# A change to a kernel

A Trainium2 kernel in Tile for eight cores. Each change is traced through the code before it is run; then its result is given, and at the end why.

## The inputs

From the reference program:

~~~python
kernel_name = 'mk_prb_d1_jaxref_r4_cb0548'
~~~

The reference program's inputs, by name, type and shape, before any split over the cores:

~~~text
L0_attn_hidden_states: bfloat16 [2, 4096, 256]
L0_attn_W_in: bfloat16 [256, 1288]
L0_attn_conv_w: bfloat16 [768, 4]
L0_attn_conv_b: bfloat16 [768]
L0_attn_dt_bias: bfloat16 [8]
L0_attn_A_log: bfloat16 [8]
L0_attn_D: bfloat16 [8]
L0_attn_rms_w: bfloat16 [512]
L0_attn_W_out: bfloat16 [512, 256]
L0_attn_ln_g: bfloat16 [256]
L0_attn_ln_b: bfloat16 [256]
L0_ffn_weight: bfloat16 [256, 256]
L0_ffn_aux_weight1: bfloat16 [256, 256]
L0_ffn_aux_weight2: bfloat16 [256, 256]
L0_ffn_bias: bfloat16 [256]
~~~

## The kernel

This version passes the check below. Parts that the changes do not touch are left out, as marked.

~~~python
import numpy as np
import concourse.bass as bass
from concourse import mybir
from concourse.replica_groups import get_cc_xor_peer_info
F32 = mybir.dt.float32
BF16 = mybir.dt.bfloat16
ACT = mybir.ActivationFunctionType
ALU = mybir.AluOpType
ET = mybir.EngineType
PSUM = bass.MemoryType.PSUM
P = 128
NC = 8
T = P * NC
DM = 256
NH = 8
# ... lines 16 to 18 left out
def bc(ap, axis, n):
    return ap.unsqueeze(axis).to_broadcast(
        list(ap.shape[:axis]) + [n] + list(ap.shape[axis:])
    )
# ... lines 23 to 26 left out
def kernel(tc, ins, outs):
# ... lines 28 to 36 left out
    import contextlib
    with contextlib.ExitStack() as st:
        cp = st.enter_context(tc.sbuf_pool(name="cp", bufs=1))
        wk = st.enter_context(tc.sbuf_pool(name="wk", bufs=2))
        ps_big = st.enter_context(tc.psum_pool(name="ps_big", bufs=3))
        ps_st = st.enter_context(tc.psum_pool(name="ps_st", bufs=2))
        ps_sm = st.enter_context(tc.psum_pool(name="ps_sm", bufs=2))
        ps_ms = st.enter_context(tc.psum_pool(name="ps_ms", bufs=1))
        srecv = cp.tile([P, 3, 528], BF16, name="srecv")
        recv = cp.tile([P, 7, NC, DM], BF16, name="recv")
        nc.vector.memset(srecv[:], 0.0)
        cc = st.enter_context(
            tc.collective(
                replica_groups=[list(range(8))],
                shared_outs=[srecv[:], recv[:]],
                sems=1 + NC,
            )
        )
        pid = nc.sync.partition_id()
        x_sb = cp.tile([P, NC + 1, DM], BF16, name="x_sb")
        nc.vector.memset(x_sb[:, NC, :], 0.0)
        xv = hs[bass.ds(pid * T, T), :].rearrange("(c p) d -> p c d", p=P)
        nc.sync.dma_start(out=x_sb[:, 0:4, :], in_=xv[:, 0:4, :])
        nc.sync.dma_start(out=x_sb[:, 4:8, :], in_=xv[:, 4:8, :])
        hp_ = nc.sync.snap((pid * T + (2 * 4096 - 3)) % (2 * 4096))
        nc.sync.dma_start(out=x_sb[0:3, NC, :], in_=hs[bass.ds(hp_, 3), :])
        hmask = cp.tile([P, 1], F32, name="hmask")
        nc.sync.dma_start(out=hmask[0:3, :], in_=mask_tab[bass.ds(pid, 1), :].to_broadcast([3, 1]))
        alog = cp.tile([P, NH], BF16, name="alog")
        nc.scalar.dma_start(out=alog[:], in_=ins[pfx + "A_log"][:].unsqueeze(0).to_broadcast([P, NH]))
        dtb = cp.tile([P, NH], BF16, name="dtb")
        nc.scalar.dma_start(out=dtb[:], in_=ins[pfx + "dt_bias"][:].unsqueeze(0).to_broadcast([P, NH]))
        convw = cp.tile([P, 6, 2, 4], BF16, name="convw")
        cwv = ins[pfx + "conv_w"][:, :].rearrange("(t b c) k -> c t b k", b=2, c=64)
        for sh in range(2):
            nc.scalar.dma_start(out=convw[64 * sh:64 * sh + 64], in_=cwv)
        convb = cp.tile([P, 2], BF16, name="convb")
        nc.scalar.dma_start(out=convb[:], in_=ins[pfx + "conv_b"][512:768].rearrange("(t p) -> p t", p=P))
        w_sb = cp.tile([P, 2, 1288], BF16, name="w_sb")
        wv = w_in[:, :].rearrange("(k p) n -> p k n", p=P)
        nc.scalar.dma_start(out=w_sb[:, :, 512:1288], in_=wv[:, :, 512:1288])
        cbx = cp.tile([P, 512], BF16, name="cbx")
        nc.vector.memset(cbx[:], 0.0)
        nc.sync.dma_start(out=cbx[0:1, :], in_=ins[pfx + "conv_b"][0:512].unsqueeze(0))
        dsb = cp.tile([P, NH], BF16, name="dsb")
        nc.sync.dma_start(out=dsb[:], in_=ins[pfx + "D"][:].unsqueeze(0).to_broadcast([P, NH]))
        nc.sync.dma_start(out=w_sb[:, :, 0:512], in_=wv[:, :, 0:512])
        ffw = cp.tile([P, 3, 2, DM], BF16, name="ffw")
        for i, nm in enumerate(["L0_ffn_weight", "L0_ffn_aux_weight1", "L0_ffn_aux_weight2"]):
            nc.sync.dma_start(out=ffw[:, i], in_=ins[nm][:, :].rearrange("(k p) n -> p k n", p=P))
        wo_sb = cp.tile([P, 4, DM], BF16, name="wo_sb")
        nc.sync.dma_start(out=wo_sb[:], in_=ins[pfx + "W_out"][:, :].rearrange("(k p) n -> p k n", p=P))
        rmsw = cp.tile([P, 4], BF16, name="rmsw")
        nc.sync.dma_start(out=rmsw[:], in_=ins[pfx + "rms_w"][:].rearrange("(t p) -> p t", p=P))
        g_bc = cp.tile([P, DM], BF16, name="g_bc")
        nc.sync.dma_start(out=g_bc[:], in_=ins[pfx + "ln_g"][:].unsqueeze(0).to_broadcast([P, DM]))
        b_bc = cp.tile([P, DM], BF16, name="b_bc")
        nc.sync.dma_start(out=b_bc[:], in_=ins[pfx + "ln_b"][:].unsqueeze(0).to_broadcast([P, DM]))
        fbias = cp.tile([P, DM], BF16, name="fbias")
        nc.vector.memset(fbias[:], 0.0)
        nc.sync.dma_start(out=fbias[0:1, :], in_=ins["L0_ffn_bias"][:].unsqueeze(0))
        ones = cp.tile([P, P], BF16, name="ones")
        nc.vector.memset(ones[:], 1.0)
        ident = cp.tile([P, P], BF16, name="ident")
        nc.gpsimd.affine_select(out=ident[:], in_=ones[:], pattern=[[-1, P]], compare_op=ALU.is_equal,
                                fill=0.0, base=0, channel_multiplier=1)
        triu = cp.tile([P, P], BF16, name="triu")
        nc.gpsimd.affine_select(out=triu[:], in_=ones[:], pattern=[[1, P]], compare_op=ALU.is_ge,
                                fill=0.0, base=0, channel_multiplier=-1)
        slow = cp.tile([P, P], BF16, name="slow")
        nc.gpsimd.affine_select(out=slow[:], in_=ones[:], pattern=[[-1, P]], compare_op=ALU.is_gt,
                                fill=0.0, base=0, channel_multiplier=1)
        e0 = cp.tile([P, P], BF16, name="e0")
        nc.gpsimd.affine_select(out=e0[:], in_=ones[:], pattern=[[0, P]], compare_op=ALU.is_equal,
                                fill=0.0, base=0, channel_multiplier=1)
        inv512 = cp.tile([P, 1], BF16, name="inv512")
        nc.vector.memset(inv512[:], 1.0 / 512.0)
        epsc = cp.tile([P, 1], F32, name="epsc")
        nc.vector.memset(epsc[:], EPS)
        cdiag = cp.tile([P, 6, 2, 2, 64], BF16, name="cdiag")
        order = [4, 0, 1, 2, 3]
        for ts in (slice(4, 6), slice(0, 2), slice(2, 4)):
            for sh in range(2):
                pr = slice(64 * sh, 64 * sh + 64)
                nc.gpsimd.affine_select(
                    out=cdiag[pr, ts].rearrange("p t b k c -> p (t b k) c"),
                    in_=convw[pr, ts].rearrange("p t b (k two) -> p (t b k) two", two=2)[:, :, sh:sh + 1].to_broadcast([64, 8, 64]),
                    pattern=[[0, 8], [-1, 64]], compare_op=ALU.is_equal, fill=0.0, base=0, channel_multiplier=1)
        dident = cp.tile([P, NH, P], BF16, name="dident")
        warm = ps_ms.tile([P, 512], F32, name="warm", tag="ms")
        wrhs = cp.tile([P, 512], BF16, name="wrhs")
        nc.vector.memset(wrhs[:], 0.0)
# ... lines 129 to 136 stand in the diff
        nbias = cp.tile([P, NC + 1], F32, name="nbias")
        xn = cp.tile([P, NC + 1, DM], BF16, name="xn")
        xnT = cp.tile([P, 2, T], BF16, name="xnT")
        xnTh = cp.tile([P, 2, 4], BF16, name="xnTh")
        def ln_norm(eng, c):
            eng.tensor_scalar(out=xn[:, c, :], in0=x_sb[:, c, :], scalar1=mv[:, c, 0:1],
                              scalar2=rstd[:, c:c + 1], op0=ALU.subtract, op1=ALU.mult)
        def ln_stats(cs):
            for c in cs:
                nc.vector.bn_stats(out=st6[:, c, :], in_=x_sb[:, c, :])
            for c in cs:
                nc.vector.bn_aggr(out=mv[:, c, :], in_=st6[:, c, :])
        def ln_rstd(lo, hi):
            nc.scalar.activation(rstd[:, lo:hi], mv[:, lo:hi, 1], ACT.Ln, bias=epsc[:])
            nc.scalar.activation(rstd[:, lo:hi], rstd[:, lo:hi], ACT.Exp, scale=-0.5)
        def ln_apply(lo):
            hi = lo + 4
            nc.vector.scalar_tensor_tensor(out=nbias[:, lo:hi], in0=mv[:, lo:hi, 0], scalar=-1.0, in1=rstd[:, lo:hi],
                                           op0=ALU.mult, op1=ALU.mult)
            ln_norm(nc.vector, lo)
            ln_norm(nc.vector, lo + 1)
            ln_norm(nc.vector, lo + 3)
            nc.scalar.activation(xn[:, lo + 2, :], x_sb[:, lo + 2, :], ACT.Identity, bias=nbias[:, lo + 2:lo + 3],
                                 scale=rstd[:, lo + 2:lo + 3])
        def xn_transpose(hf):
            for k in range(2):
                pt = ps_sm.tile([P, 512], BF16, name="pt", tag="sm")
                for j in range(4):
                    nc.tensor.transpose(pt[:, j * P:(j + 1) * P], xn[:, hf * 4 + j, k * P:(k + 1) * P], ident[:])
                nc.scalar.copy(xnT[:, k, hf * 512:(hf + 1) * 512], pt[:])
        ln_stats([0, 1, 2, 3])
        ln_rstd(0, 4)
        ln_stats([4, 5])
        ln_apply(0)
        xn_transpose(0)
        ln_stats([6, 7, NC])
        ln_rstd(4, 9)
        nc.vector.tensor_mul(rstd[0:3, NC:NC + 1], rstd[0:3, NC:NC + 1], hmask[0:3, :])
        ln_apply(4)
        ln_norm(nc.vector, NC)
        aexp = cp.tile([P, NH], F32, name="aexp")
        nc.scalar.activation(aexp[:], alog[:], ACT.Exp)
        xn_transpose(1)
        pth = ps_sm.tile([P, 2, 4], BF16, name="pth", tag="sm")
        for k in range(2):
            nc.tensor.transpose(pth[:, k, :], xn[:, NC, k * P:(k + 1) * P], ident[:, 0:4])
        nc.vector.tensor_copy(xnTh[:], pth[:])
        pre = cp.tile([P, 6, T + 4], BF16, name="pre")
        act = cp.tile([P, 2, T], BF16, name="act")
        convbf = cp.tile([P, 2], F32, name="convbf")
        nc.vector.tensor_copy(convbf[:], convb[:])
        def pre_proj(hf, t):
            pp = ps_big.tile([P, 512], F32, name="pp", tag="big")
            for k in range(2):
# ... lines 191 to 197 stand in the diff
                for sh in range(2):
                    nc.sync.dma_start(out=stk[64 * sh:64 * sh + 64, ts, b, j0:j1],
                                      in_=pre[64 * b:64 * b + 64, ts, j0 + sh:j1 + sh])
        def conv(hf, t):
            pc = ps_big.tile([P, 512], F32, name="pc", tag="big")
            for p in range(2):
                for b in range(2):
                    nc.tensor.matmul(pc[64 * b:64 * b + 64, :], lhsT=cdiag[:, t, b, p, :],
                                     rhs=stk[:, t, b, 1 + 2 * p + hf * 512:1 + 2 * p + hf * 512 + 512],
                                     start=(p == 0), stop=(p == 1), skip_group_check=True)
            nc.scalar.activation(act[:, t - 4, hf * 512:(hf + 1) * 512], pc[:], ACT.Silu, bias=convbf[:, t - 4:t - 3])
        php = ps_sm.tile([P, 6, 4], F32, name="php", tag="sm")
        for t in range(6):
            for k in range(2):
# ... lines 212 to 279 stand in the diff
        btok = cp.tile([P, NC, P], BF16, name="btok")
        sl = cp.tile([P, NC - 1, 512], BF16, name="sl")
        def b_tok(hf):
            pb = ps_sm.tile([P, 512], BF16, name="pb", tag="sm")
            for j in range(4):
# ... lines 285 to 291 stand in the diff
                    for p in range(2):
                        nc.tensor.matmul(px[:, t * P + 64 * b:t * P + 64 * b + 64],
                                         lhsT=stk[:, t, b, 1 + 2 * p + c * P:1 + 2 * p + (c + 1) * P],
# ... lines 295 to 305 stand in the diff
                nc.scalar.copy(sl[:, 0, :], pst[:])
                return
            sn = sl[:, c, :] if c < NC - 1 else ssend[:, 0:512]
            sd = wk.tile([P, 512], BF16, name="sd")
            nc.vector.tensor_tensor(out=heads(sd[:]), in0=heads(sl[:, c - 1, :]), in1=per_head(dec[:, c, :]), op=ALU.mult)
# ... lines 311 to 317 stand in the diff
            nc.scalar.activation(zs[:, t, hf * 512:(hf + 1) * 512], pz[:], ACT.Silu)
        fT = cp.tile([P, 2, DM], BF16, name="fT")
        uT = cp.tile([P, 2, DM], BF16, name="uT")
        fw = cp.tile([P, 2, DM], BF16, name="fw")
        def ffn_w(step):
            if step == 0:
                ptw = ps_sm.tile([P, 2, DM], BF16, name="ptw", tag="sm")
# ... lines 325 to 345 stand in the diff
            for j in range(2):
                nc.tensor.matmul(pf[:, j, :], lhsT=e0[:], rhs=fbias[:], start=True, stop=False)
                for k in range(2):
                    nc.tensor.matmul(pf[:, j, :], lhsT=xnT[:, k, (c + j) * P:(c + j + 1) * P], rhs=fw[:, k, :],
                                     start=False, stop=(k == 1))
            th = wk.tile([P, 2, DM], BF16, name="th")
            nc.scalar.activation(th[:], pf[:], ACT.Tanh)
            nc.gpsimd.tensor_tensor(out=tsum[:, c:c + 2], in0=tsum[:, c:c + 2], in1=th[:], op=ALU.add)
        gm = cp.tile([P, NC, P], BF16, name="gm")
        cdec = ecsb
        def g_half(hf):
            pg = ps_sm.tile([P, 4, P], F32, name="pg", tag="sm")
            for j in range(4):
                c = hf * 4 + j
                nc.tensor.matmul(pg[:, j, :], lhsT=act[:, 0, c * P:(c + 1) * P], rhs=act[:, 1, c * P:(c + 1) * P],
                                 start=True, stop=True)
            nc.vector.tensor_tensor(out=gm[:, hf * 4:hf * 4 + 4, :], in0=pg[:], in1=bc(triu[:], 1, 4), op=ALU.mult)
# ... lines 363 to 410 stand in the diff
            for q2 in range(q + 1, 4):
                peer = get_cc_xor_peer_info(arm.logical, q ^ q2, node_id_4=arm.node_id_4)
                cc.remote_dma(srecv[:, q, :], ssend[:], remote_sem=cc.sems[0], pid=peer.peer_pid,
                              routing_id=peer.peer_routing_id, dma_engine_mask=peer.peer_dma_mask)
            inc = 0
            for q2 in range(q):
                peer_l = arm.logical ^ q ^ q2
                inc += bin(get_cc_xor_peer_info(peer_l, q ^ q2, node_id_4=arm.node_id_4).peer_dma_mask).count("1")
            if inc:
                cc.wait_inc(cc.sems[0], inc, acquire=[srecv[:]])
        dAtri = cp.tile([P, NC, NH, P], BF16, name="dAtri")
        def tri(c):
            nc.gpsimd.affine_select(out=dAtri[:, c], in_=bc(dA[:, c, :], 2, P), pattern=[[0, NH], [1, P]],
                                    compare_op=ALU.is_ge, fill=0.0, base=0, channel_multiplier=-1)
        tri(0)
# ... lines 426 to 446 stand in the diff
        sI = pre[:].rearrange("p t j -> p (t j)")[:, 0:NC * 512].rearrange("p (c j) -> p c j", c=NC)
        msum = ps_ms.tile([P, 512], F32, name="msum", tag="ms")
# ... lines 449 to 468 stand in the diff
            nc.vector.tensor_tensor(out=s0, in0=ta[:], in1=srecv[:, 2, 0:512], op=ALU.add)
# ... lines 470 to 478 stand in the diff
                nc.tensor.matmul(o(h), lhsT=heads(xtok[:, c, :])[:, h // 2, :, h % 2], rhs=dident[:, h, :],
                                 start=(h < 2), stop=False, skip_group_check=True)
            for h in range(NH):
                nc.tensor.matmul(o(h), lhsT=heads(xdt[:, c, :])[:, h // 2, :, h % 2], rhs=mm[:, h, :], start=False,
                                 stop=False, skip_group_check=True)
            if c:
                for h in range(NH):
                    nc.tensor.matmul(o(h), lhsT=heads(sl[:, c - 1, :])[:, h // 2, :, h % 2], rhs=cdec[:, c, h, :],
                                     start=False, stop=False, skip_group_check=True)
# ... lines 488 to 497 stand in the diff
            for t in range(4):
# ... lines 499 to 542 stand in the diff
            base = arm.logical - rank
            if rank:
                peer = get_cc_xor_peer_info(arm.logical, rank, node_id_4=arm.node_id_4)
                for c in range(NC):
                    cc.remote_dma(recv[:, rank - 1, c, :], obuf[:, c, :], remote_sem=cc.sems[1 + c], pid=peer.peer_pid,
                                  routing_id=peer.peer_routing_id, dma_engine_mask=peer.peer_dma_mask)
            else:
                inc = sum(
                    bin(get_cc_xor_peer_info(base + r, r, node_id_4=arm.node_id_4).peer_dma_mask).count("1")
                    for r in range(1, 8)
                )
                for c in range(NC):
                    nc.sync.dma_start(out=ov[:, 0, c, :], in_=obuf[:, c, :])
                    cc.wait_inc(cc.sems[1 + c], inc, acquire=[recv[:, :, c, :]])
                    nc.sync.dma_start(out=ov[:, 1:8, c, :], in_=recv[:, :, c, :])
~~~

## The check

Each version is built for the chip and then run in the instruction-level simulator with its race detector on. The run must end, and the outputs must be finite and agree with the reference within bounds. A version can fail by a data race, a semaphore race, a deadlock, NaN or inf, wrong values, a read of memory that it has not written, or a refusal by the build. The simulator fills memory that was never written with NaN and refuses most reads of bytes that still belong to an earlier tile. Tile gives a tile its slot at its first write; tiles of one tag take their slots in the order in which the code first writes them, while other ready work may be reordered; a deadlock over slots is found when the kernel is built.

## Change 1, to the kernel above

~~~diff
--- before.py
+++ after.py
@@ -129,8 +129,7 @@
         for i in range(16):
             nc.tensor.matmul(warm[:], lhsT=ones[:], rhs=wrhs[:], start=True, stop=True)
         nc.scalar.preload_act_table_set("natural_log_exp_and_others")
-        ms1 = st.enter_context(contextlib.ExitStack())
-        ms1.enter_context(tc.manual_schedule(engines={ET.Activation, ET.DVE}))
+        st.enter_context(tc.manual_schedule(engines={ET.Activation, ET.DVE, ET.PE}))
         st6 = cp.tile([P, NC + 1, 6], F32, name="st6")
         mv = cp.tile([P, NC + 1, 2], F32, name="mv")
         rstd = cp.tile([P, NC + 1], F32, name="rstd")
@@ -191,7 +190,10 @@
                 nc.tensor.matmul(pp[:], lhsT=w_sb[:, k, 512 + t * P:512 + (t + 1) * P],
                                  rhs=xnT[:, k, hf * 512:(hf + 1) * 512], start=(k == 0), stop=(k == 1))
             dst = pre[:, t, 4 + hf * 512:4 + (hf + 1) * 512]
-            nc.scalar.copy(dst, pp[:])
+            if hf == 0 and t != 5:
+                nc.scalar.copy(dst, pp[:])
+            else:
+                nc.vector.tensor_copy(dst, pp[:])
         stk = cp.tile([P, 6, 2, T + 4], BF16, name="stk")
         def stack(ts, j0, j1):
             for b in range(2):
@@ -212,68 +214,6 @@
                 nc.tensor.matmul(php[:, t, :], lhsT=w_sb[:, k, 512 + t * P:512 + (t + 1) * P], rhs=xnTh[:, k, :],
                                  start=(k == 0), stop=(k == 1))
         nc.vector.tensor_copy(pre[:, :, 1:4], php[:, :, 0:3])
-        dtp = ps_sm.tile([P, NC, NH], F32, name="dtp", tag="sm")
-        for c in range(NC):
-            for k in range(2):
-                nc.tensor.matmul(dtp[:, c, :], lhsT=xnT[:, k, c * P:(c + 1) * P], rhs=w_sb[:, k, 1280:1288],
-                                 start=(k == 0), stop=(k == 1))
-        pre_proj(0, order[0])
-        pre_proj(0, order[1])
-        dtr = cp.tile([P, NC, NH], F32, name="dtr")
-        nc.vector.tensor_tensor(out=dtr[:], in0=dtp[:], in1=bc(dtb[:], 1, NC), op=ALU.add)
-        dta = cp.tile([P, NC * NH], F32, name="dta")
-        dtf = dtr[:].rearrange("p c h -> p (c h)")
-        nc.vector.scalar_tensor_tensor(out=dta[:], in0=dtf, scalar=-1.0, in1=dtf, op0=ALU.mult, op1=ALU.min)
-        nc.scalar.activation(dta[:], dta[:], ACT.Exp)
-        nc.scalar.activation(dta[:], dta[:], ACT.Ln, bias=1.0)
-        pre_proj(0, order[2])
-        pre_proj(0, order[3])
-        wst = cp.tile([P, 4, 6], F32, name="wst")
-        wmv = cp.tile([P, 4, 2], F32, name="wmv")
-        for t in range(2):
-            nc.vector.bn_stats(out=wst[:, t, :], in_=wo_sb[:, t, :])
-        dt = cp.tile([P, NC, NH], BF16, name="dt")
-        nc.vector.scalar_tensor_tensor(out=dta[:], in0=dtf, scalar=0.0, in1=dta[:], op0=ALU.max, op1=ALU.add)
-        dA = cp.tile([P, NC, NH], BF16, name="dA")
-        nc.vector.scalar_tensor_tensor(out=dA[:], in0=dta[:].rearrange("p (c h) -> p c h", h=NH), scalar=-1.0,
-                                       in1=bc(aexp[:], 1, NC), op0=ALU.mult, op1=ALU.mult)
-        nc.vector.tensor_copy(dt[:].rearrange("p c h -> p (c h)"), dta[:])
-        dAf = dA[:].rearrange("p c h -> p (c h)")
-        cums = ps_sm.tile([P, 5, 64], F32, name="cums", tag="sm")
-        nc.tensor.matmul(cums[:, 0, :], lhsT=slow[:], rhs=dAf, start=True, stop=True)
-        nc.tensor.matmul(cums[:, 1, :], lhsT=ones[:], rhs=dAf, start=True, stop=True)
-        for c in range(NC):
-            nc.tensor.matmul(cums[:, 2, c * NH:64], lhsT=ones[:], rhs=bc(dA[:, c, :], 1, NC - c), start=(c == 0),
-                             stop=(c == NC - 1), skip_group_check=True)
-        for t in range(2, 4):
-            nc.vector.bn_stats(out=wst[:, t, :], in_=wo_sb[:, t, :])
-        for t in range(4):
-            nc.vector.bn_aggr(out=wmv[:, t, :], in_=wst[:, t, :])
-        nc.tensor.matmul(cums[0:64, 3:5, :], lhsT=dAf, rhs=triu[:], start=True, stop=True)
-        decs = cp.tile([P, 3, NC, NH], BF16, name="decs")
-        nc.scalar.activation(decs[:].rearrange("p a c h -> p (a c h)"), cums[:, 0:3, :].rearrange("p a n -> p (a n)"),
-                             ACT.Exp)
-        dec, cumd = decs[:, 1], decs[:, 2]
-        ecs = cp.tile([64, P], BF16, name="ecs")
-        nc.scalar.activation(ecs[:], cums[0:64, 3:5, :].rearrange("p a n -> p (a n)"), ACT.Exp)
-        fdec = cp.tile([P, NC, NH], BF16, name="fdec")
-        nc.vector.tensor_tensor(out=fdec[:].rearrange("p c h -> p (c h)"), in0=decs[:, 0].rearrange("p c h -> p (c h)"),
-                                in1=dta[:], op=ALU.mult)
-        ssend = cp.tile([P, 528], BF16, name="ssend")
-        nc.vector.tensor_copy(ssend[:, 512:528].bitcast(F32), cums[:, 2, 56:64])
-        rmsf = cp.tile([P, 4], F32, name="rmsf")
-        nc.vector.tensor_copy(rmsf[:], rmsw[:])
-        woc = cp.tile([P, 4, DM], BF16, name="woc")
-        for t in range(4):
-            nc.vector.tensor_scalar(out=woc[:, t, :], in0=wo_sb[:, t, :], scalar1=wmv[:, t, 0:1],
-                                    scalar2=rmsf[:, t:t + 1], op0=ALU.subtract, op1=ALU.mult)
-        pre_proj(0, order[4])
-        stack(slice(4, 5), 1, 515)
-        stack(slice(0, 4), 1, 515)
-        ms1.close()
-        st.enter_context(tc.manual_schedule(engines={ET.Activation}))
-        nc.gpsimd.affine_select(out=dident[:], in_=bc(dsb[:], 2, P), pattern=[[0, NH], [-1, P]],
-                                compare_op=ALU.is_equal, fill=0.0, base=0, channel_multiplier=1)
         ecsb = cp.tile([P, NC, NH, P], BF16, name="ecsb")
         xtok = cp.tile([P, NC, 512], BF16, name="xtok")
         xdt = cp.tile([P, NC, 512], BF16, name="xdt")
@@ -285,7 +225,7 @@
                 nc.tensor.transpose(pb[:, j * P:(j + 1) * P], act[:, 0, (hf * 4 + j) * P:(hf * 4 + j + 1) * P], ident[:])
             nc.scalar.copy(btok[:, hf * 4:hf * 4 + 4, :].rearrange("p c n -> p (c n)"), pb[:])
         def conv_x(c):
-            px = ps_st.tile([P, 512], F32, name="px", tag="st")
+            px = ps_big.tile([P, 512], F32, name="px", tag="big")
             nc.tensor.matmul(px[:], lhsT=e0[:], rhs=cbx[:], start=True, stop=False, skip_group_check=True)
             for t in range(4):
                 for b in range(2):
@@ -295,11 +235,14 @@
                                          rhs=cdiag[:, t, b, p, :], start=False, stop=(p == 1), skip_group_check=True)
             nc.scalar.activation(xtok[:, c, :].rearrange("p (t q two) -> p t two q", t=4, two=2),
                                  px[:].rearrange("p (t two q) -> p t two q", t=4, two=2), ACT.Silu)
-        def state_chunk(c):
-            xf = wk.tile([P, 512], BF16, name="xf")
+        xfs = {}
+        def x_scale(c):
+            xf = xfs[c] = wk.tile([P, 512], BF16, name="xf", bufs=3)
             nc.vector.tensor_tensor(out=heads(xf[:]), in0=heads(xtok[:, c, :]), in1=per_head(fdec[:, c, :]), op=ALU.mult)
             nc.gpsimd.tensor_tensor(out=heads(xdt[:, c, :]), in0=heads(xtok[:, c, :]), in1=per_head(dt[:, c, :]),
                                     op=ALU.mult)
+        def state_chunk(c):
+            xf = xfs.pop(c)
             pst = ps_st.tile([P, 512], F32, name="pst", tag="st")
             nc.tensor.matmul(pst[:], lhsT=btok[:, c, :], rhs=xf[:], start=True, stop=True)
             if c == 0:
@@ -311,7 +254,7 @@
             nc.vector.tensor_tensor(out=sn, in0=sd[:], in1=pst[:], op=ALU.add)
         zs = cp.tile([P, 4, T], BF16, name="zs")
         def z_proj(hf, t):
-            pz = ps_big.tile([P, 512], F32, name="pz", tag="big")
+            pz = ps_sm.tile([P, 512], F32, name="pz", tag="sm")
             for k in range(2):
                 nc.tensor.matmul(pz[:], lhsT=w_sb[:, k, t * P:(t + 1) * P], rhs=xnT[:, k, hf * 512:(hf + 1) * 512],
                                  start=(k == 0), stop=(k == 1))
@@ -325,21 +268,21 @@
                 for i in range(2):
                     for j in range(2):
                         nc.tensor.transpose(ptw[:, j, i * P:(i + 1) * P], ffw[:, 0, i, j * P:(j + 1) * P], ident[:])
-                nc.scalar.copy(fT[:], ptw[:])
+                nc.vector.tensor_copy(fT[:], ptw[:])
             elif step == 1:
                 pu = ps_sm.tile([P, 2, DM], F32, name="pu", tag="sm")
                 for e in range(2):
                     for k in range(2):
                         nc.tensor.matmul(pu[:, e, :], lhsT=ffw[:, 1, k, e * P:(e + 1) * P], rhs=fT[:, k, :],
                                          start=(k == 0), stop=(k == 1))
-                nc.scalar.copy(uT[:], pu[:])
+                nc.vector.tensor_copy(uT[:], pu[:])
             else:
                 pu2 = ps_sm.tile([P, 2, DM], F32, name="pu2", tag="sm")
                 for i in range(2):
                     for k in range(2):
                         nc.tensor.matmul(pu2[:, i, :], lhsT=uT[:, k, i * P:(i + 1) * P], rhs=ffw[:, 2, k, :],
                                          start=(k == 0), stop=(k == 1))
-                nc.scalar.copy(fw[:], pu2[:])
+                nc.vector.tensor_copy(fw[:], pu2[:])
         tsum = cp.tile([P, NC, DM], BF16, name="tsum")
         def ffn(c):
             pf = ps_sm.tile([P, 2, DM], F32, name="pf", tag="sm")
@@ -363,48 +306,112 @@
         def c_decay(c):
             nc.vector.tensor_tensor(out=cdec[:, c], in0=ecsb[:, c], in1=bc(act[:, 1, c * P:(c + 1) * P], 1, NH),
                                     op=ALU.mult)
-        for t in order:
-            pre_proj(1, t)
+        dtp = ps_sm.tile([P, NC, NH], F32, name="dtp", tag="sm")
+        for c in range(NC):
+            for k in range(2):
+                nc.tensor.matmul(dtp[:, c, :], lhsT=xnT[:, k, c * P:(c + 1) * P], rhs=w_sb[:, k, 1280:1288],
+                                 start=(k == 0), stop=(k == 1))
+        pre_proj(0, order[0])
+        pre_proj(0, order[1])
+        dtr = cp.tile([P, NC, NH], F32, name="dtr")
+        nc.vector.tensor_tensor(out=dtr[:], in0=dtp[:], in1=bc(dtb[:], 1, NC), op=ALU.add)
+        dta = cp.tile([P, NC * NH], F32, name="dta")
+        dtf = dtr[:].rearrange("p c h -> p (c h)")
+        nc.vector.scalar_tensor_tensor(out=dta[:], in0=dtf, scalar=-1.0, in1=dtf, op0=ALU.mult, op1=ALU.min)
+        nc.scalar.activation(dta[:], dta[:], ACT.Exp)
+        nc.scalar.activation(dta[:], dta[:], ACT.Ln, bias=1.0)
+        pre_proj(0, order[2])
+        pre_proj(0, order[3])
+        wst = cp.tile([P, 4, 6], F32, name="wst")
+        wmv = cp.tile([P, 4, 2], F32, name="wmv")
+        ffn_w(0)
+        dt = cp.tile([P, NC, NH], BF16, name="dt")
+        nc.vector.scalar_tensor_tensor(out=dta[:], in0=dtf, scalar=0.0, in1=dta[:], op0=ALU.max, op1=ALU.add)
+        dA = cp.tile([P, NC, NH], BF16, name="dA")
+        nc.vector.scalar_tensor_tensor(out=dA[:], in0=dta[:].rearrange("p (c h) -> p c h", h=NH), scalar=-1.0,
+                                       in1=bc(aexp[:], 1, NC), op0=ALU.mult, op1=ALU.mult)
+        nc.vector.tensor_copy(dt[:].rearrange("p c h -> p (c h)"), dta[:])
+        dAf = dA[:].rearrange("p c h -> p (c h)")
+        cums = ps_sm.tile([P, 5, 64], F32, name="cums", tag="sm")
+        nc.tensor.matmul(cums[:, 0, :], lhsT=slow[:], rhs=dAf, start=True, stop=True)
+        nc.tensor.matmul(cums[:, 1, :], lhsT=ones[:], rhs=dAf, start=True, stop=True)
+        for c in range(NC):
+            nc.tensor.matmul(cums[:, 2, c * NH:64], lhsT=ones[:], rhs=bc(dA[:, c, :], 1, NC - c), start=(c == 0),
+                             stop=(c == NC - 1), skip_group_check=True)
+        nc.tensor.matmul(cums[0:64, 3:5, :], lhsT=dAf, rhs=triu[:], start=True, stop=True)
+        decs = cp.tile([P, 3, NC, NH], BF16, name="decs")
+        nc.scalar.activation(decs[:].rearrange("p a c h -> p (a c h)"), cums[:, 0:3, :].rearrange("p a n -> p (a n)"),
+                             ACT.Exp)
+        dec, cumd = decs[:, 1], decs[:, 2]
+        ecs = cp.tile([64, P], BF16, name="ecs")
+        nc.scalar.activation(ecs[:], cums[0:64, 3:5, :].rearrange("p a n -> p (a n)"), ACT.Exp)
+        fdec = cp.tile([P, NC, NH], BF16, name="fdec")
+        nc.vector.tensor_tensor(out=fdec[:].rearrange("p c h -> p (c h)"), in0=decs[:, 0].rearrange("p c h -> p (c h)"),
+                                in1=dta[:], op=ALU.mult)
+        ssend = cp.tile([P, 528], BF16, name="ssend")
+        nc.vector.tensor_copy(ssend[:, 512:528].bitcast(F32), cums[:, 2, 56:64])
+        ffn_w(1)
+        pre_proj(0, order[4])
+        stack(slice(4, 5), 1, 515)
+        stack(slice(0, 4), 1, 515)
+        nc.scalar.preload_act_table_set("silu_and_others")
+        nc.gpsimd.affine_select(out=dident[:], in_=bc(dsb[:], 2, P), pattern=[[0, NH], [-1, P]],
+                                compare_op=ALU.is_equal, fill=0.0, base=0, channel_multiplier=1)
+        pre_proj(1, 4)
         stack(slice(4, 5), 515, 1027)
+        pre_proj(1, 0)
+        z_proj(0, 0)
+        pre_proj(1, 1)
+        conv(0, 4)
+        pre_proj(1, 2)
+        ffn_w(2)
+        z_proj(0, 1)
+        pre_proj(1, 3)
         stack(slice(0, 4), 515, 1027)
+        b_tok(0)
+        pre_proj(0, 5)
+        z_proj(0, 2)
+        pre_proj(1, 5)
+        stack(slice(5, 6), 1, 1027)
         nc.sync.dma_start(out=ecs_dram[:, :], in_=ecs[:])
         nc.sync.dma_start(out=ecsb[:].rearrange("p c h l -> p (c h l)"),
                           in_=ecs_dram[:, :].rearrange("a b -> (a b)").unsqueeze(0).to_broadcast([P, 64 * P]))
-        ffn_w(0)
-        nc.scalar.preload_act_table_set("silu_and_others")
-        z_proj(0, 0)
-        z_proj(0, 1)
-        ffn_w(1)
-        conv(0, 4)
-        b_tok(0)
-        z_proj(0, 2)
+        z_proj(0, 3)
+        ffn(0)
         conv_x(0)
-        ffn_w(2)
         conv_x(1)
+        x_scale(0)
+        z_proj(1, 0)
+        conv_x(2)
+        x_scale(1)
         state_chunk(0)
-        z_proj(0, 3)
-        conv_x(2)
+        conv(1, 4)
+        conv_x(3)
+        x_scale(2)
         state_chunk(1)
-        pre_proj(0, 5)
-        conv_x(3)
-        state_chunk(2)
-        pre_proj(1, 5)
-        stack(slice(5, 6), 1, 1027)
-        conv(1, 4)
-        state_chunk(3)
         b_tok(1)
         conv_x(4)
-        z_proj(1, 0)
+        x_scale(3)
+        state_chunk(2)
+        z_proj(1, 1)
         conv_x(5)
+        x_scale(4)
+        state_chunk(3)
+        z_proj(1, 2)
+        conv_x(6)
+        x_scale(5)
         state_chunk(4)
-        z_proj(1, 1)
-        conv_x(6)
+        z_proj(1, 3)
+        conv_x(7)
+        x_scale(6)
         state_chunk(5)
-        z_proj(1, 2)
-        conv_x(7)
+        conv(0, 5)
+        x_scale(7)
         state_chunk(6)
-        z_proj(1, 3)
+        conv(1, 5)
+        g_half(0)
         state_chunk(7)
+        g_half(1)
         for arm in tc.SwitchCoreId([ET.Pool], n=128):
             rank = arm.logical % 8
             q = rank % 4
@@ -426,21 +433,26 @@
         tri(1)
         for c in range(NC):
             nc.gpsimd.tensor_tensor(out=tsum[:, c], in0=x_sb[:, c, :], in1=b_bc[:], op=ALU.add)
-        conv(0, 5)
-        conv(1, 5)
-        ffn(0)
-        g_half(0)
+        c_decay(0)
         ffn(2)
-        g_half(1)
+        c_decay(1)
         ffn(4)
+        c_decay(2)
         ffn(6)
+        c_decay(3)
         for c in range(2, NC):
             tri(c)
-        for c in range(NC):
-            c_decay(c)
+        rmsf = cp.tile([P, 4], F32, name="rmsf")
+        nc.vector.tensor_copy(rmsf[:], rmsw[:])
+        woc = cp.tile([P, 4, DM], BF16, name="woc")
+        for t in range(4):
+            nc.vector.bn_stats(out=wst[:, t, :], in_=wo_sb[:, t, :])
+        for t in range(4):
+            nc.vector.bn_aggr(out=wmv[:, t, :], in_=wst[:, t, :])
+        for t in range(4):
+            nc.vector.tensor_scalar(out=woc[:, t, :], in0=wo_sb[:, t, :], scalar1=wmv[:, t, 0:1],
+                                    scalar2=rmsf[:, t:t + 1], op0=ALU.subtract, op1=ALU.mult)
         nc.scalar.preload_act_table_set("natural_log_exp_and_others")
-        mms = {}
-        ys = {}
         pos = {}
         hcs = {}
         obuf = cp.tile([P, NC, DM], BF16, name="obuf")
@@ -449,20 +461,20 @@
         r1 = cp.tile([P, NC], F32, name="r1")
         r2 = cp.tile([P, NC], F32, name="r2")
         ss2 = cp.tile([P, NC], F32, name="ss2")
-        def decay_matrix(c):
-            mm = dAtri[:, c]
+        ees = {}
+        def seg_exp(c):
+            ees[c] = wk.tile([P, NH, P], BF16, name="ee")
             for i in range(2):
                 seg = ps_big.tile([P, 4, P], F32, name="seg", tag="big")
                 nc.tensor.matmul(seg[:], lhsT=slow[:], rhs=dAtri[:, c, 4 * i:4 * i + 4, :], start=True, stop=True)
-                ee = wk.tile([P, 4, P], BF16, name="ee")
-                nc.scalar.activation(ee[:], seg[:], ACT.Exp)
-                nc.vector.tensor_tensor(out=mm[:, 4 * i:4 * i + 4, :], in0=ee[:], in1=bc(gm[:, c, :], 1, 4), op=ALU.mult)
-            mms[c] = mm
+                nc.scalar.activation(ees[c][:, 4 * i:4 * i + 4, :], seg[:], ACT.Exp)
+        def decay_mul(c):
+            nc.vector.tensor_tensor(out=dAtri[:, c], in0=ees.pop(c)[:], in1=bc(gm[:, c, :], 1, NH), op=ALU.mult)
         def init_state():
             drx = cp.tile([P, 3, NH], BF16, name="drx")
             nc.scalar.activation(drx[:, 1:3], srecv[:, 1:3, 512:528].bitcast(F32), ACT.Exp)
             s0 = sI[:, 0, :]
-            ta = wk.tile([P, 512], BF16, name="ta")
+            ta = wk.tile([P, 512], BF16, name="ta", bufs=1)
             nc.vector.tensor_tensor(out=heads(ta[:]), in0=heads(srecv[:, 0, 0:512]), in1=per_head(drx[:, 1]), op=ALU.mult)
             nc.vector.tensor_tensor(out=ta[:], in0=ta[:], in1=srecv[:, 1, 0:512], op=ALU.add)
             nc.vector.tensor_tensor(out=heads(ta[:]), in0=heads(ta[:]), in1=per_head(drx[:, 2]), op=ALU.mult)
@@ -470,9 +482,10 @@
             for c in range(1, NC):
                 eng = nc.vector if c < 3 else nc.gpsimd
                 eng.tensor_tensor(out=heads(sI[:, c, :]), in0=heads(s0), in1=per_head(cumd[:, c - 1]), op=ALU.mult)
-        def y_chunk(c):
-            py = ps_st.tile([P, 4, P], F32, name="py", tag="st")
-            mm = mms.pop(c)
+        pys, yqs = {}, {}
+        def y_mm(c):
+            py = pys[c] = ps_st.tile([P, 4, P], F32, name="py", tag="st")
+            mm = dAtri[:, c]
             def o(h):
                 return py[64 * (h % 2):64 * (h % 2) + 64, h // 2, :]
             for h in range(NH):
@@ -488,10 +501,14 @@
             for h in range(NH):
                 nc.tensor.matmul(o(h), lhsT=heads(sI[:, c, :])[:, h // 2, :, h % 2], rhs=cdec[:, c, h, :],
                                  start=False, stop=True, skip_group_check=True)
+        def y_gate(c):
             y = wk.tile([P, 4, P], BF16, name="y")
-            nc.vector.tensor_tensor(out=y[:], in0=py[:], in1=zs[:, :, c * P:(c + 1) * P], op=ALU.mult)
+            nc.vector.tensor_tensor(out=y[:], in0=pys.pop(c)[:], in1=zs[:, :, c * P:(c + 1) * P], op=ALU.mult)
             ysq = wk.tile([P, 4, P], BF16, name="ysq")
             nc.scalar.activation(ysq[:], y[:], ACT.Square)
+            yqs[c] = y, ysq
+        def out_proj(c):
+            y, ysq = yqs.pop(c)
             if c % 2 == 0:
                 pos[c // 2] = ps_sm.tile([P, 2, DM], F32, name="po", tag="sm")
             po = pos[c // 2][:, c % 2, :]
@@ -499,44 +516,54 @@
                 nc.tensor.matmul(po, lhsT=y[:, t, :], rhs=woc[:, t, :], start=(t == 0), stop=(t == 3))
             for t in range(4):
                 nc.tensor.matmul(msum[:, c:c + 1], lhsT=ysq[:, t, :], rhs=inv512[:], start=(t == 0), stop=(t == 3))
-        def norm_a(p):
-            rr = r1[:, 2 * p:2 * p + 2]
-            nc.scalar.activation(rr, msum[:, 2 * p:2 * p + 2], ACT.Ln, bias=epsc[:])
-            nc.scalar.activation(rr, rr, ACT.Exp, scale=-0.5)
-            for j in range(2):
-                c = 2 * p + j
+        def norm_a(lo, hi):
+            nc.scalar.activation(r1[:, lo:hi], msum[:, lo:hi], ACT.Ln, bias=epsc[:])
+            nc.scalar.activation(r1[:, lo:hi], r1[:, lo:hi], ACT.Exp, scale=-0.5)
+            for c in range(lo, hi):
                 hcs[c] = wk.tile([P, DM], BF16, name="hc", bufs=4)
-                nc.vector.scalar_tensor_tensor(out=hcs[c][:], in0=pos[p][:, j, :], scalar=r1[:, c:c + 1],
+                nc.vector.scalar_tensor_tensor(out=hcs[c][:], in0=pos[c // 2][:, c % 2, :], scalar=r1[:, c:c + 1],
                                                in1=xn[:, c, :], op0=ALU.mult, op1=ALU.add)
-        def norm_b(p):
-            for j in range(2):
-                c = 2 * p + j
-                hsq = wk.tile([P, DM], BF16, name="hsq")
+        def norm_b(lo, hi):
+            for c in range(lo, hi):
+                hsq = wk.tile([P, DM], BF16, name="hsq", bufs=1)
                 nc.scalar.activation(hsq[:], hcs[c][:], ACT.Square, scale=1.0 / 16.0, accum_out=ss2[:, c:c + 1])
-        def norm_c(p):
-            rr = r2[:, 2 * p:2 * p + 2]
-            nc.scalar.activation(rr, ss2[:, 2 * p:2 * p + 2], ACT.Ln, bias=epsc[:])
-            nc.scalar.activation(rr, rr, ACT.Exp, scale=-0.5)
-            for j in range(2):
-                c = 2 * p + j
+            nc.scalar.activation(r2[:, lo:hi], ss2[:, lo:hi], ACT.Ln, bias=epsc[:])
+            nc.scalar.activation(r2[:, lo:hi], r2[:, lo:hi], ACT.Exp, scale=-0.5)
+        def norm_c(lo, hi):
+            for c in range(lo, hi):
                 uu = wk.tile([P, DM], BF16, name="uu")
                 nc.vector.scalar_tensor_tensor(out=uu[:], in0=hcs[c][:], scalar=r2[:, c:c + 1], in1=g_bc[:],
                                                op0=ALU.mult, op1=ALU.mult)
                 nc.vector.tensor_tensor(out=obuf[:, c, :], in0=uu[:], in1=tsum[:, c, :], op=ALU.add)
-        decay_matrix(0)
-        decay_matrix(1)
+        seg_exp(0)
         init_state()
-        for i in range(NC + 3):
-            if i + 2 < NC:
-                decay_matrix(i + 2)
-            if i % 2 == 0 and 2 <= i <= NC:
-                norm_a(i // 2 - 1)
-            if i < NC:
-                y_chunk(i)
-            if i % 2 == 0 and 2 <= i <= NC:
-                norm_b(i // 2 - 1)
-            if i % 2 == 1 and 3 <= i:
-                norm_c((i - 3) // 2)
+        decay_mul(0)
+        seg_exp(1)
+        c_decay(4)
+        decay_mul(1)
+        seg_exp(2)
+        c_decay(5)
+        y_mm(0)
+        decay_mul(2)
+        for i in range(NC):
+            if i + 1 < NC:
+                y_mm(i + 1)
+            y_gate(i)
+            if i + 3 < NC:
+                seg_exp(i + 3)
+            out_proj(i)
+            if i % 2 == 1 and i >= 3:
+                norm_c(i - 3, i - 1)
+            if i + 3 < NC:
+                decay_mul(i + 3)
+            if i < 2:
+                c_decay(6 + i)
+            if i % 2 == 1:
+                norm_a(i - 1, i + 1)
+            if i % 2 == 0 and i >= 2:
+                norm_b(i - 2, i)
+        norm_b(NC - 2, NC)
+        norm_c(NC - 2, NC)
         ov = out[:, :, :].rearrange("b t d -> (b t) d").rearrange("(r c p) d -> p r c d", r=8, p=P)
         for arm in tc.SwitchCoreId([ET.Pool, ET.SP], n=128):
             rank = arm.logical % 8
~~~

### Trace

1. The hunks in order.
 - Scheduling: one `manual_schedule` over Activation, DVE and PE replaces `ms1`.
 - `pre_proj`: the copy out of `pp` (tag "big", 3 slots) goes to VectorE when hf=1 or t=5.
 - The block from `dtp` to `dident` moves below the helper definitions.
 - `px` moves from "st" to "big". `x_scale` is split out of `state_chunk`, with `xf` at bufs=3. `pz` moves from "big" to "sm" (2 slots).
 - `ffn_w` copies go to VectorE.
 - The middle is reordered: `ffn(0)`, `conv(0, 5)`, `conv(1, 5)` and both `g_half` calls now come before the state exchange, and `rmsf`/`woc` after it.
 - The tail splits into `seg_exp`/`decay_mul`, `y_mm`/`y_gate`/`out_proj` and new `norm_*` ranges. `ee` doubles; `ta` and `hsq` get bufs=1.

2. Fixed order with "sm" slots: can PE wait on itself? After `php` the order is `dtp`, `ptw`, `cums`, `pu`. `ptw` takes the slot that the `php` copy frees. `cums` takes the one freed by the `dtr` add; that add precedes the `fT` copy on VectorE. `pu` needs the `ptw` slot, freed by `nc.vector.tensor_copy(fT[:], ptw[:])`, which is written before the VectorE work that needs `cums`. The next `pz` needs the `cums` slot, whose readers `decs`, `ecs` and `ssend` all come earlier. No cycle here.

3. "big" slots: each of `pp`, `pc`, `px` has its one reader written directly after its matmuls. With three slots the fourth allocation waits for a reader earlier in the order. The two `seg` tiles per `seg_exp` are read by the Exp in the same loop trip. This closes.

4. New names in the moved block. `x_scale` reads `fdec` and `dt`, and `state_chunk` reads `dec` and `ssend`; these are variables of `kernel`, bound in the moved block before the first `x_scale(0)`. `ecs` is bound before the DMA to `ecs_dram`. `wst` and `wmv` are bound before the later `bn_stats`. The names resolve.

5. `stk` coverage. `stack(slice(4, 5), 1, 515)` reads `pre` columns 1 to 515 over both shifts; columns 1:4 come from `php` and 4:516 from `pre_proj(0, 4)`. The 515 to 1027 part follows `pre_proj(1, 4)`. For t=0..3 the second part follows `pre_proj(1, 3)`, when all four are done. For t=5, both projections precede `stack(slice(5, 6), 1, 1027)`. `conv(0, 4)` reads `stk` columns 1 to 514, all filled. `conv_x(3)` ends at column 514, `conv_x(7)` at 1026. All are written.

6. `xf`: `x_scale(0)`, `x_scale(1)`, `state_chunk(0)`, `x_scale(2)`, and so on. At most two tiles are live against three slots; at the end `x_scale(7)` precedes `state_chunk(6)`, again two live. `state_chunk(4)` reads `btok` from `b_tok(1)`, which is written earlier. Good.

7. `ffn(0)` now stands after `z_proj(0, 3)`. Are its operands ready? `xnT` is complete and `fw` comes from `ffn_w(2)`. The last line of `ffn` is `nc.gpsimd.tensor_tensor(out=tsum[:, c:c + 2], in0=tsum[:, c:c + 2], in1=th[:], op=ALU.add)`. It reads `tsum[:, 0:2]`. Who wrote those bytes?

8. `tsum = cp.tile([P, NC, DM], BF16, name="tsum")` only names the tile. Its initial value comes from `for c in range(NC): nc.gpsimd.tensor_tensor(out=tsum[:, c], in0=x_sb[:, c, :], in1=b_bc[:], op=ALU.add)`. That loop is unchanged context after `tri(1)`, below the first `SwitchCoreId`. Before the change `ffn(0)` stood after it; now it stands before it. No memset of `tsum` is printed, and the left-out lines at the top precede the tile's creation.

9. Could Pool, which is outside the manual schedule, run the init first? In program order `ffn(0)` writes `tsum[:, 0:2]` and the loop writes the same bytes later. The tracked write-after-write dependency keeps the add first, so the read of unwritten bytes occurs on every schedule. The later loop then overwrites columns 0 and 1 with x + b, so the Tanh term of chunks 0 and 1 is lost as well. With the poison ignored, `norm_c` would still write `obuf[:, 0:2]` without that term.

10. SBUF growth is `ee` +2048, `xf` +1024, `ta` -1024, `hsq` -512, net +1536 bytes per partition. The printed large `cp` tiles, from `recv` 28672, `stk` 24672, `ecsb` and `dAtri` 16384 each down to `ssend` 1056, add up to 189488. The small ones at 32-byte padding add 2752, with 16 more of padding for `pre`. `wk` holds `xf` 3072, `sd` 2048, `th` 2048, `ee` 4096, `ta` 1024, `y` 2048, `ysq` 2048, `hc` 2048, `hsq` 512 and `uu` 1024, which is 19968. The sum is 212224. The Trainium skill's SBUF page puts usable space at about 208 KiB, or 212992. It fits by several hundred bytes on the printed tiles, assuming that padding.

11. Tail order. `y_mm(1)` at i=0 needs `decay_mul(1)`, done in the prologue; `y_mm(4)` at i=3 needs `decay_mul(4)`, done at i=1. `c_decay(6)` at i=0 and `c_decay(7)` at i=1 precede `y_mm(6)` at i=5. `py`: `y_mm(i + 1)` takes the slot freed by `y_gate(i - 1)`. `ee` has at most two live. `po` of pair p is read by `norm_a` at i=2p+1, before a third is needed.

12. Norms. `norm_b(0, 2)` at i=2, `norm_c(0, 2)` at i=3, then `norm_a(2, 4)`. With `hc` at 4 slots, `norm_a(4, 6)` at i=5 follows `norm_c(2, 4)`. The last pair is finished by the two calls after the loop. The ranges 0..8 are covered once each.

13. Engine legality: the copies moved to VectorE read PSUM and write SBUF, which the Trainium skill's PSUM page permits. `pz`, at 512 fp32, fills exactly one bank. The Pool add in `ffn` touches only SBUF.

14. Weighing: slots, space, coverage and tail order close. The one certain fault is the read of `tsum[:, 0:2]` by `ffn(0)` before its initialising loop. It is met before any output is compared, so the missing Tanh term ranks after it. A NaN report from the same poisoned bytes is the nearest alternative form. The forecast is a read of never-written memory.

Verdict before the run: it reads memory that it has not written, or goes out of bounds (chance of passing: 3 in 100).

### Result

The version read memory that it had not written, or went out of bounds.

~~~text
concourse.bass_interp.WorkerFailure: Worker process crashed during simulation: 1 (exit code 1), 2 (exit code 1), 3 (exit code 1), 4 (exit code 1), 5 (exit code 1), 6 (exit code 1), 7 (exit code 1), 8 (exit code 1)
Worker 1 raised RuntimeError: Attempt to read data for sbuf tensor tsum_302 (id: 54) accessed memory that's uninitialized
(The other workers' errors are in this exception's `raised`, and on stderr.)
~~~

## Trying a fix

Steps 7 to 9 found this fault: `tsum_302` (id: 54) is their tile `tsum`, read uninitialized by `ffn(0)`; all eight workers crashed. The initialising loop must precede the first `ffn`. Moving the loop up, rather than `ffn(0)` down, keeps the new early `ffn(0)`.

~~~diff
--- before.py
+++ after.py
@@ -378,4 +378,6 @@
                           in_=ecs_dram[:, :].rearrange("a b -> (a b)").unsqueeze(0).to_broadcast([P, 64 * P]))
         z_proj(0, 3)
+        for c in range(NC):
+            nc.gpsimd.tensor_tensor(out=tsum[:, c], in0=x_sb[:, c, :], in1=b_bc[:], op=ALU.add)
         ffn(0)
         conv_x(0)
@@ -432,6 +434,4 @@
         tri(0)
         tri(1)
-        for c in range(NC):
-            nc.gpsimd.tensor_tensor(out=tsum[:, c], in0=x_sb[:, c, :], in1=b_bc[:], op=ALU.add)
         c_decay(0)
         ffn(2)
~~~

All eight chunks of `tsum` are written once before any `ffn` adds to them, and nothing overwrites the Tanh term. `x_sb` and `b_bc` are loaded far above. No tile or byte is added, and Pool waits on no later slot. What remains is a fault in the reordered exchange or tail that the crash hid; the slot counts there close on the printed lines. Chance of passing: 85 in 100.

The patched version passed the check.

The pass confirms that the early read of `tsum` was the failure and that no other fault stops the check; the patched version was not run on a chip. The patch cures the fault: every `ffn` now adds onto x + b. It gives up the loop's place below the exchange. Moving `ffn(0)` back below the loop would also do, at the price of part of the change.

## Why change 1 failed

The check fails a version whose add reads bytes it has not written, and an in-place add reads its own output. Tile orders accesses to the same bytes as the code writes them, so it cannot bring a later first write forward. Before the change the loop stood above every `ffn` call in program order, and that alone protected the add.

A chip would be harmed too (not run): the late loop overwrites those columns with x + b, so chunks 0 and 1 lose their Tanh term, by the code alone.

The trace in hindsight. The forecast was right. Steps 7 to 9 decided it and hold.

Step 1 is incomplete rather than false in "The block from `dtp` to `dident` moves below the helper definitions": the `bn_stats`/`bn_aggr` lines and `rmsf`/`woc` inside it went further, to after `c_decay(3)`, which the same step says for `rmsf` and `woc` alone.

Step 10 misnames its range: the `cp` tiles from `recv` down to `ssend` 1056 add up to 181552, and its 189488 also counts the printed tiles of 1024, 512 and 256 bytes from `cbx` and `wrhs` to `ones` and `e0`, but not `dtr`, `dta` and `ecs`, which are in its 2752. Its total of 212224 stands and rests on the stated padding; the lines left out all come before the pools are opened. The first run shows that the failing version was built and reached simulation, which settles the space and slot doubts of steps 2, 3 and 10 for the build. The patched version, with the same tiles, ran to the end with right values, which bears out the tail order of steps 11 and 12.

To carry over. When a call that accumulates in place, such as `ffn(0)` on `tsum`, is moved earlier, find the first writer of the bytes it reads and check that this writer still comes before it and none re-initialises them afterwards.
